# A change to a kernel

A Trainium2 kernel in raw Bass. Each change is traced through the code before it is run; then its result is given, and at the end why.

## The inputs

From the reference program:

~~~python
kernel_name = 'mk_seq_postln_d2_jaxref_r8_3ea232'
~~~

The reference program's inputs, by name, type and shape:

~~~text
L0_attn_x: float32 [4, 512, 256]
L0_attn_wq: float32 [256, 256]
L0_attn_wk: float32 [256, 64]
L0_attn_wv: float32 [256, 64]
L0_attn_wo: float32 [256, 256]
L0_attn_sink: float32 [1, 16, 1, 1]
L0_ffn_w_gate: int8 [256, 1024]
L0_ffn_w_up: int8 [256, 1024]
L0_ffn_w_down: int8 [1024, 256]
L0_ffn_s_gate: float32 [1024]
L0_ffn_s_up: float32 [1024]
L0_ffn_s_down: float32 [256]
L1_attn_w_qkv: float32 [768, 256]
L1_attn_b_qkv: float32 [768]
L1_attn_w_out: float32 [256, 256]
L1_attn_b_out: float32 [256]
L1_ffn_gate_w: float32 [16, 256]
L1_ffn_w1: bfloat16 [16, 176, 256]
L1_ffn_w2: bfloat16 [16, 256, 176]
L1_ffn_w3: bfloat16 [16, 176, 256]
L1_ffn_sw1: bfloat16 [352, 256]
L1_ffn_sw2: bfloat16 [256, 352]
L1_ffn_sw3: bfloat16 [352, 256]
~~~

## The kernel

This version passes the check below. Parts that the changes do not touch are left out, as marked.

~~~python
import numpy as np
import concourse.bass as bass
from concourse import mybir
from contextlib import ExitStack
F32, F32R, BF16 = mybir.dt.float32, mybir.dt.float32r, mybir.dt.bfloat16
I8, I32, U32 = mybir.dt.int8, mybir.dt.int32, mybir.dt.uint32
ALU = mybir.AluOpType
ACT = mybir.ActivationFunctionType
AX = mybir.AxisListType
P = 128
B, T, C = 4, 512, 256
NT, KC = T // P, C // P
H, HD = 16, 16
KVH0 = 4
HALF_WINDOW = 64
NG, GH = 4, 4
NQKV = (C + 2 * KVH0 * HD, 3 * C)
QKH = (H + KVH0, 2 * H)
INTER = 1024
NI = INTER // P
E, I = 16, 176
# ... lines 22 to 24 left out
TOK = B * T
CX = C + 2
TT = B * NT
NS = (2 * TOK + E * (P - 1)) // P
EPS = 1e-5
SCALE = HD ** -0.5
MASKED = -1e30
STACK = 64
SHIFT = 3 * HD
PAIRS = H // 2
# ... lines 35 to 49 left out
PARTS = ([[(0, 0), (1, 192)], [(2, 0), (3, 256)]],
         [[(0, 0)], [(1, 0), (3, 384)], [(2, 0)]])
# ... lines 52 to 57 stand in the diff
MAX_ITEMS = tuple([(t, j) for t in range(NT) for j in range(GH // MAX_HEADS[l][t])] for l in (0, 1))
SUM_BANKS = ((0, 1, 2, 3), (4, 5, 2, 3), (0, 1, 5, 0))
K_BANK = (4, 6)
class Signal:
    def __init__(self, sem, per, primed=0, before=0):
        self.sem, self.per, self.primed, self.before = sem, per, primed, before
# ... lines 64 to 67 left out
STEP_TURNS = (NS - PEELED) // STEPS
def run_steps(eng, step):
    assert PEELED + STEPS * STEP_TURNS == NS
    def straight(q):
        step(q, q % 4, lambda stage: 0 <= q - stage < NS, lambda stage: (q - stage) // 4)
# ... lines 73 to 77 left out
    for q in range(NS, NS + 3):
# ... lines 79 to 87 left out
def build(nc, x, wqkv0, wo0, sink, w_gate, w_up, w_down, s_gate, s_up, s_down,
# ... lines 89 to 96 left out
        sem = ctx.enter_context(nc.semaphore(name))
        return [Signal(sem, sum(raises), 0, sum(raises[:i])) for i in range(len(raises))]
    xs_dram = nc.dram_tensor("slot_x", (NS * P, CX), F32, kind="Internal").ap()
    ys_dram = nc.dram_tensor("token_y", (2 * TOK + 2 * NS * P, C), F32, kind="Internal").ap()
    with ctx:
        ps = ctx.enter_context(nc.psum_tensor("ps", [P, 8, 512], F32))
        ident = sb("ident", [P, P])
        ident_r = sb("ident_r", [P, P], F32R)
        ident_b = sb("ident_b", [P, P], BF16)
        band = sb("band", [P, 256], BF16)
        causal_q = sb("causal_q", [P, P], BF16)
# ... lines 108 to 114 left out
        iota_e = sb("iota_e", [P, E])
        zeros = sb("zeros", [P, C])
        empty = sb("empty", [P, NS, 2])
        tri = sb("tri", [P, P], BF16)
        ones_b = sb("ones_b", [P, P], BF16)
        scan_keep = sb("scan_keep", [P, E, TT])
        ones_e = sb("ones_e", [P, E])
        iota_s = sb("iota_s", [P, NS])
# ... lines 123 to 125 left out
        bout_r = sb("bout_r", [P, C], F32R)
        ones_r = sb("ones_r", [P, P], F32R)
        xT = sb("xT", [P, 2, KC, T], F32R)
        y_tmp = sb("y_tmp", [P, 2, C])
        gw_raw = sb("gw_raw", [P, KC, E])
        gw_s = sb("gw_s", [P, 2, KC, E], F32R)
# ... lines 132 to 138 left out
        wg_sb = sb("wg_sb", [P, KC, INTER], F32R)
        wu_sb = sb("wu_sb", [P, KC, INTER], F32R)
        wd_sb = sb("wd_sb", [P, NI, C], F32R)
# ... lines 142 to 146 left out
        bqkv_r = sb("bqkv_r", [P, 3 * C], F32R)
        q_st = [sb(f"q_st{l}", [P, H, STACK], F32R) for l in (0, 1)]
        kT = sb("kT", [P, H, T], F32R)
        k_st = sb("k_st", [P, H, STACK], F32R)
        v_aug = [v_aug0, sb("v_aug1", [P, NT, H, 32])]
        wqkv_s, wo_s = [wqkv0_s, wqkv1_s], [wo0_s, wo1_s]
# ... lines 153 to 175 left out
        w_raw = [sb(f"w_raw{i}", [P, KC, n]) for i, n in enumerate((NQKV[0], C, NQKV[1], C))]
        bias_raw = sb("bias_raw", [P, 4 * C])
# ... lines 178 to 234 left out
        w_in = [signal(f"w_in{i}", 0) for i in range(4)]
        consts_in = signal("consts_in", 0)
        w_int8 = signal("w_int8", 0)
        made = signal("made", 0)
        w_hi = signal("w_hi", 0)
        w_lo = signal("w_lo", 0)
# ... lines 241 to 249 left out
        bias_in, bias_split = signal("bias_in", 0), signal("bias_split", 0)
# ... lines 251 to 267 left out
        zero_x = signal("zero_x", 0)
        shared_in = signal("shared_in", 0)
        w13_in, w2_in, gw_in = signal("w13_in", 0), signal("w2_in", 0), signal("gw_in", 0)
        gw_split = signal("gw_split", 0)
# ... lines 272 to 287 left out
        empty_in = signal("empty_in", 0)
        tok_in = signal("tok_in", 0)
        back = w13_sb[:].rearrange("p e k n -> p (e k n)")[:, 0:TT * 2 * C].bitcast(F32).rearrange("p (t k c) -> p t k c", t=TT, k=2)
        block = ctx.enter_context(nc.Block())
# ... lines 292 to 301 stand in the diff
                        sp.wait_ge(*sh_out[l].at(b, g + 1))
                        for parity in (0, 1):
                            sp.dma_start(qT[STACK * parity + SHIFT:STACK * parity + SHIFT + 1, 2 * g:2 * g + 2, :].bitcast(F32),
                                         shift_row[parity:GH:2, g % 2, :].bitcast(F32)).then_inc(sh_row[g][l].sem, 16)
# ... lines 306 to 311 stand in the diff
            def load(q, r):
                if not (isinstance(q, int) and q < 4):
                    sp.wait_ge(xs_tr.sem, q - 3)
                    sp.wait_ge(dst_put.sem, q - 3)
                sp.dma_start(xs_sb[:, r, :], xs_dram.rearrange("(s p) c -> s p c", p=P)[q]).then_inc(xs_in[r].sem, 16)
            sp.wait_ge(scattered.sem, 16 * 2 * TT)
            for q in range(4):
                load(q, q)
            for m in range((NS - 4) // 4):
                for r in range(4):
                    load(m * 4 + (4 + r), r)
            for q in range(4 + (NS - 4) // 4 * 4, NS):
                load(q, q % 4)
            y_rows = ys_dram[0:2 * TOK, :].rearrange("(t p k) c -> p t k c", p=P, k=2)
            for r in range(4):
                sp.wait_ge(ys_kept[r].sem, 16 * len(range(r, NS, 4)))
            for g in range(0, B, 2):
                sp.dma_start(back[:, g * NT:(g + 1) * NT, :, :], y_rows[:, g * NT:(g + 1) * NT, :, :]).then_inc(back_in[g].sem, 16)
            for g in range(B):
                sp.wait_ge(y_norm.sem, (g + 1) * NT)
                sp.dma_start(out[g].rearrange("(t p) c -> p t c", p=P), y_all[:, g * NT:(g + 1) * NT, :]).then_inc(y_out.sem, 16)
            sp.wait_ge(y_out.sem, 16 * B)
        @block.gpsimd
        def _(pool):
            n_made = [0]
            def then(ins):
                n_made[0] += 1
                ins.then_inc(made.sem, 1)
                pool.wait_ge(made.sem, n_made[0])
            pool.wait_ge(start_dve.sem, 1)
            pool.iota(empty[:, :, 0], pattern=[[2 * P, NS]], base=2 * TOK, channel_multiplier=2,
                      allow_small_or_imprecise_dtypes=True).then_inc(empty_in.sem, 1)
            pool.iota(x_all[:, :, C], pattern=[[2 * P, TT]], base=0, channel_multiplier=2,
                      allow_small_or_imprecise_dtypes=True).then_inc(tok_in.sem, 1)
# ... lines 346 to 391 stand in the diff
                if t >= 1:
                    pool.wait_ge(*roped[0].at(b, t))
                cos = rot[:, t, 0, :].unsqueeze(1).to_broadcast([P, nh, HD])
# ... lines 395 to 397 left out
                pool.tensor_copy(v_aug[0][:, t, :, 0:HD],
# ... lines 399 to 403 left out
            def batch(b, last):
# ... lines 405 to 409 left out
                for l in (0, 1):
# ... lines 411 to 416 left out
                    for g in range(NG):
                        for p, part in enumerate(PARTS[l]):
# ... lines 419 to 422 left out
                            for kt, col in part:
                                q0, n = key_tile_queries(l, kt)
                                for lo_q, hi_q, base, sign in unseen(l, kt):
                                    sel = prob[:, buf, :, col + lo_q - q0:col + hi_q - q0]
                                    ins = pool.affine_select(out=sel, in_=sel, compare_op=ALU.is_ge, fill=0.0, base=base,
                                                             pattern=[[0, GH], [sign, hi_q - lo_q]], channel_multiplier=-sign)
# ... lines 429 to 437 left out
                    if l == 0:
                        for m in range(NI):
                            pool.wait_ge(*f_hi.at(b, m + 1))
                            pool.tensor_tensor(out=fT[:, 1, m, :], in0=fuse_sb[:, m % 2, :],
                                               in1=fT[:, 0, m, :].bitcast(F32), op=ALU.subtract).then_inc(f_lo.sem, 1)
# ... lines 443 to 448 stand in the diff
            pool.wait_ge(zero_x.sem, 32)
            pool.wait_ge(slotted.sem, 1)
            pool.wait_ge(tok_in.sem, 1)
            for t in range(TT):
                for k in (0, 1):
                    pool.indirect_dma_start(out=xs_dram, out_offset=bass.IndirectOffsetOnAxis(ap=slot[:, t, k:k + 1], axis=0),
# ... lines 455 to 461 left out
            for m in range((NS - 3) // 4):
                for i in range(4):
                    store(m * 4 + (3 + i), (3 + i) % 4)
            for t in range(0, TT, 2):
                pool.wait_ge(y_var.sem, t + 2)
                pool.tensor_tensor(out=rstd2[:, t:t + 2], in0=mv2[:, t:t + 2, 1], in1=neg_half[:].to_broadcast([P, 2]),
# ... lines 468 to 496 stand in the diff
                               ps[:, bank0 + t % 2, 0:C].rearrange("p (k q) -> p k q", k=KC),
                               ACT.Copy).then_inc(hi[n].sem, 1)
            def logits_out(turn):
                act.wait_ge(*logits.at(turn, 1))
                act.activation(logit_all[:, turn * NT:(turn + 1) * NT, :], ps[:, 0, 0:NT * E].rearrange("p (t e) -> p t e", e=E), ACT.Copy).then_inc(logit_kept.sem, 1)
            def head_step(b, k):
                if k < NT:
                    split_hi(b, "x0", k, bank0=0)
                if 1 <= k <= NT:
                    act.wait_ge(*qkv[0].at(b, k))
                    act.activation(qkv_tile(0, k - 1), ps[:, 2, 0:NQKV[0]], ACT.Copy).then_inc(qkv_out.sem, 1)
            def stack(b, l, t):
# ... lines 509 to 512 left out
                act.activation(q_st[l][:, :, 0:2 * HD].rearrange("p h (r d) -> p h r d", r=2),
                               q.unsqueeze(2).to_broadcast([P, H, 2, HD]), ACT.Copy).then_inc(st_hi[l].sem, 1)
                if t >= 1:
                    act.wait_ge(*k_tr[l].at(b, t))
                nk = QKH[l] - H
                k = rot_tile(l, t)[:, C:C + nk * HD].rearrange("p (h d) -> p h d", d=HD)
                if l == 1:
                    kd = k_st[:, :, 0:4 * HD].rearrange("p h (r d) -> p h r d", r=2)[:, :, :, 0:HD]
                    act.activation(kd, k.unsqueeze(2).to_broadcast([P, H, 2, HD]), ACT.Copy).then_inc(st_hi[l].sem, 1)
                else:
                    kk = k_st[:, 0:2 * KVH0, :].rearrange("p (h r) s -> p h r s", r=2)
                    kb = k.unsqueeze(2).to_broadcast([P, KVH0, 2, HD])
                    act.activation(kk[:, :, :, 0:HD], kb, ACT.Copy)
                    act.activation(kk[:, :, :, 2 * HD:3 * HD], kb, ACT.Copy).then_inc(st_hi[l].sem, 1)
                if t >= 1:
                    stack_out(b, l, t - 1)
            def stack_out(b, l, t):
                act.wait_ge(*q_tr[l].at(b, t + 1))
                act.activation(qT[:, :, t * P:(t + 1) * P], ps[:, 2:4, :].rearrange("p a (n q) -> p (a n) q", q=P),
                               ACT.Copy).then_inc(q_out[l].sem, 1)
                n_blk = (KVH0, PAIRS)[l]
                act.wait_ge(*k_tr[l].at(b, t + 1))
                act.activation(kT[STACK:P, 1:2 * n_blk:2, t * P:(t + 1) * P],
                               ps[STACK:P, K_BANK[l]:K_BANK[l] + 2, :].rearrange("p a (n q) -> p (a n) q", q=P)[:, 0:n_blk, :],
                               ACT.Copy).then_inc(k_odd[l].sem, 1)
            def batch(b, last):
# ... lines 539 to 544 stand in the diff
                            act.wait_ge(*qkv[1].at(b, t + 1))
                            act.activation(v_aug[1][:, t, :, 0:HD], ps[:, (1, 5)[t % 2], 0:C].rearrange("p (h d) -> p h d", d=HD),
                                           ACT.Copy).then_inc(v_put[1].sem, 1)
                            stack(b, 1, t)
                        stack_out(b, 1, NT - 1)
                    def shift_out(g):
# ... lines 551 to 553 left out
                        act.activation(shift_row[:, g % 2, :], ps[0:GH, 7, :], ACT.Copy).then_inc(sh_out[l].sem, 1)
                    def oT_copy(g):
                        act.wait_ge(*pv[l].at(b, (g + 1) * n_parts))
                        if g >= 1:
# ... lines 558 to 563 stand in the diff
                            for t in (2 * s, 2 * s + 1):
                                split_hi(b - 1, "x3", t, bank0=4)
# ... lines 566 to 594 left out
                for m in range(NI):
# ... lines 596 to 600 left out
                    if m >= 1:
                        act.wait_ge(*fused.at(b, m))
                        act.activation(fT[:, 0, m - 1, :], fuse_sb[:, (m - 1) % 2, :], ACT.Copy).then_inc(f_hi.sem, 1)
                act.wait_ge(*fused.at(b, NI))
                act.activation(fT[:, 0, NI - 1, :], fuse_sb[:, (NI - 1) % 2, :], ACT.Copy).then_inc(f_hi.sem, 1)
                load_table(1, ACT.Exp)
                attention(1)
                if not last:
                    for t in range(NT):
                        stack(b + 1, 0, t)
# ... lines 611 to 628 stand in the diff
            for t in range(NT):
                split_hi(B - 1, "x3", t, bank0=4)
# ... lines 631 to 634 left out
            def shared_in_hi(t):
                act.wait_ge(xg_tr.sem, t + 1)
                act.activation(xgT[:, 0, :, t % 4 * P:(t % 4 + 1) * P],
                               ps[:, (2, 7)[t % 2], 0:C].rearrange("p (k q) -> p k q", k=KC), ACT.Copy).then_inc(xg_hi.sem, 1)
            shared_in_hi(0)
            shared_in_hi(1)
            for u in range(U + 1):
# ... lines 642 to 646 left out
                if u >= 1:
                    act.wait_ge(sh_htr.sem, u)
                    act.activation(hT[:, (u - 1) % 2, 0, :, :],
                                   ps[0:IH, 3 + (u - 1) % 2, 0:2 * P].rearrange("p (k q) -> p k q", k=2),
                                   ACT.Copy).then_inc(sh_hhi.sem, 1)
                if u < U:
                    if u == 0:
                        act.wait_ge(slotted.sem, 1)
                    act.activation(diag_w[:, u // 2, u % 2, :], ident[:], ACT.Copy,
                                   scale=topw_all[:, u // 2, u % 2:u % 2 + 1]).then_inc(diag_put.sem, 1)
            def scalar_step(q, r, on, before):
                if on(0):
                    act.wait_ge(xs_tr.sem, q + 1)
                    act.activation(xsT[:, r % 2, 0, :, :], ps[:, 3 + r % 2, 0:C].rearrange("p (k n) -> p k n", k=KC),
                                   ACT.Copy).then_inc(xs_hi.sem, 1)
# ... lines 662 to 664 left out
                if on(2):
                    act.wait_ge(e_htr.sem, q - 1)
                    act.activation(hT[:, (r - 2) % 2, 0, :, :], ps[0:IH, 5 + (r - 2) % 2, 0:2 * P].rearrange("p (k n) -> p k n", k=2),
                                   ACT.Copy).then_inc(e_hhi.sem, 1)
            run_steps(act, scalar_step)
            y_rows = ys_dram[0:2 * TOK, :].rearrange("(t p k) c -> p t k c", p=P, k=2)
            for r in range(4):
                act.wait_ge(ys_kept[r].sem, 16 * len(range(r, NS, 4)))
# ... lines 673 to 675 left out
            for t in range(TT):
                act.wait_ge(y_shift.sem, t // 2 + 1)
                act.activation(y_all[:, t, :], ps[:, t % 8, 0:C], ACT.Identity, bias=shift2[:, t:t + 1],
# ... lines 679 to 696 stand in the diff
                dve.tensor_tensor(out=xT[:, 1, :, t * P:(t + 1) * P],
                                  in0=ps[:, bank0 + t % 2, 0:C].rearrange("p (k q) -> p k q", k=KC),
                                  in1=xT[:, 0, :, t * P:(t + 1) * P].bitcast(F32),
                                  op=ALU.subtract).then_inc(lo[n].sem, 1)
            def rope(b, l, t):
# ... lines 702 to 714 left out
                for a in (0, 1):
                    dve.tensor_tensor(out=dst_[:, :, :, a], in0=src[:, :, :, 1 - a],
                                      in1=sin[:, :, a].unsqueeze(1).to_broadcast([P, nh, HD // 2]), op=ALU.mult
                                      ).then_inc(sined[l].sem, 1)
                if l == 1:
                    cos = rot[:, t, 0, :].unsqueeze(1).to_broadcast([P, nh, HD])
# ... lines 721 to 730 left out
            def stack(b, l, t):
# ... lines 732 to 735 left out
                dve.tensor_tensor(out=q_st[l][:, :, 2 * HD:3 * HD], in0=q, in1=q_st[l][:, :, 0:HD].bitcast(F32),
                                  op=ALU.subtract).then_inc(st_lo[l].sem, 1)
                dve.wait_ge(*st_hi[l].at(b, 2 * t + 2))
                k = rot_tile(l, t)[:, C:C + nk * HD].rearrange("p (h d) -> p h d", d=HD)
                if l == 1:
                    dve.tensor_tensor(out=k_st[:, :, HD:2 * HD], in0=k, in1=k_st[:, :, 0:HD].bitcast(F32),
                                      op=ALU.subtract).then_inc(st_lo[l].sem, 1)
                else:
                    kk = k_st[:, 0:2 * KVH0, :].rearrange("p (h r) s -> p h r s", r=2)
                    dve.tensor_tensor(out=kk[:, :, :, HD:2 * HD], in0=k.unsqueeze(2).to_broadcast([P, KVH0, 2, HD]),
                                      in1=kk[:, :, :, 0:HD].bitcast(F32), op=ALU.subtract).then_inc(st_lo[l].sem, 1)
# ... lines 747 to 759 left out
            def batch(b, last):
                steps = [0]
                def then(ins, carrier=False):
                    steps[0] += 1
                    ins.then_inc(dve_step.sem, 1)
                    dve.wait_ge(*dve_step.at(b, steps[0]))
                    if carrier:
                        dve.memset(carry[:, 0:1], 0.0)
# ... lines 768 to 791 left out
                def scale_tile(i, t):
                    dve.wait_ge(*rstd_done[i].at(b, t + 1))
                    dve.tensor_scalar(out=x_tile(b, t), in0=x_tile(b, t), scalar1=mv[:, t, 0:1],
                                      scalar2=rstd[:, t:t + 1], op0=ALU.subtract, op1=ALU.mult).then_inc(normed[i].sem, 1)
                def attention(l):
# ... lines 797 to 804 left out
                    def normalise(g):
# ... lines 806 to 809 left out
                        dve.tensor_tensor(
                            out=o_sb[:, :, g * GH * HD:(g + 1) * GH * HD].rearrange("p t (h d) -> p t h d", d=HD),
                            in0=o4[:, :, :, 0:HD], in1=rden[:].unsqueeze(3).to_broadcast([P, NT, GH, HD]),
# ... lines 813 to 839 left out
                for m in range(NI):
                    dve.wait_ge(*silued.at(b, m + 1))
                    dve.wait_ge(*upped.at(b, m + 1))
                    if m >= 2:
                        dve.wait_ge(*f_lo.at(b, m - 1))
# ... lines 845 to 870 stand in the diff
            for t in range(NT):
                split_lo(B - 1, "x3", t, bank0=4)
# ... lines 873 to 889 left out
            for s in (0, 1):
                ins = dve.tensor_tensor(out=hot_all[:, :, s, :], in0=iota_e[:].unsqueeze(1).to_broadcast([P, TT, E]),
                                        in1=idxf[:, :, s:s + 1].to_broadcast([P, TT, E]), op=ALU.is_equal)
            after(ins)
            dve.tensor_tensor(out=topw_all[:], in0=top8[:, :, 0:2], in1=tsum[:].unsqueeze(2).to_broadcast([P, TT, 2]), op=ALU.mult)
# ... lines 895 to 897 left out
            after(dve.tensor_tensor_scan(out=tile_inc[:].rearrange("p e t -> p (e t)"), data0=scan_keep[:].rearrange("p e t -> p (e t)"),
# ... lines 899 to 902 left out
            after(dve.tensor_tensor_scan(out=room_inc[:], data0=ones_e[:], data1=room[:], initial=0.0, op0=ALU.mult, op1=ALU.add))
# ... lines 904 to 908 left out
            for s in (0, 1):
                ins = dve.tensor_tensor(out=pos_hot[:, :, s, :], in0=pos[:], in1=hot_all[:, :, s, :], op=ALU.mult)
# ... lines 911 to 919 left out
            def shared_in_lo(t):
                dve.wait_ge(xg_hi.sem, t + 1)
                dve.tensor_tensor(out=xgT[:, 1, :, t % 4 * P:(t % 4 + 1) * P],
                                  in0=ps[:, (2, 7)[t % 2], 0:C].rearrange("p (k q) -> p k q", k=KC),
                                  in1=xgT[:, 0, :, t % 4 * P:(t % 4 + 1) * P].bitcast(F32),
                                  op=ALU.subtract).then_inc(xg_lo.sem, 1)
            shared_in_lo(0)
            shared_in_lo(1)
            for u in range(U + 2):
# ... lines 929 to 934 left out
                if 1 <= u <= U:
                    dve.wait_ge(sh_hhi.sem, u)
                    dve.tensor_tensor(out=hT[:, (u - 1) % 2, 1, :, :],
                                      in0=ps[0:IH, 3 + (u - 1) % 2, 0:2 * P].rearrange("p (k q) -> p k q", k=2),
                                      in1=hT[:, (u - 1) % 2, 0, :, :].bitcast(F32), op=ALU.subtract).then_inc(sh_hlo.sem, 1)
# ... lines 940 to 944 left out
            def vector_step(q, r, on, before):
                if on(0):
                    dve.wait_ge(xs_hi.sem, q + 1)
                    dve.tensor_tensor(out=xsT[:, r % 2, 1, :, :], in0=ps[:, 3 + r % 2, 0:C].rearrange("p (k n) -> p k n", k=KC),
                                      in1=xsT[:, r % 2, 0, :, :].bitcast(F32), op=ALU.subtract).then_inc(xs_lo.sem, 1)
# ... lines 950 to 955 left out
                if on(2):
                    dve.wait_ge(e_hhi.sem, q - 1)
                    dve.tensor_tensor(out=hT[:, (r - 2) % 2, 1, :, :], in0=ps[0:IH, 5 + (r - 2) % 2, 0:2 * P].rearrange("p (k n) -> p k n", k=2),
                                      in1=hT[:, (r - 2) % 2, 0, :, :].bitcast(F32), op=ALU.subtract).then_inc(e_hlo.sem, 1)
# ... lines 960 to 970 left out
            for t in range(TT):
# ... lines 972 to 976 left out
                for pair in ([t // 2 - 1] if t % 2 and t >= 3 else []) + ([t // 2] if t == TT - 1 else []):
                    dve.wait_ge(y_rstd.sem, pair + 1)
                    dve.scalar_tensor_tensor(out=shift2[:, 2 * pair:2 * pair + 2], in0=mv2[:, 2 * pair:2 * pair + 2, 0], scalar=-1.0,
# ... lines 980 to 987 stand in the diff
                    pe.matmul(ps[:, bank, :], ident_b[:], idle_b[:], start=True, stop=True)
            def split_tr(b, n, src, ready, t, bank0=6):
# ... lines 990 to 993 left out
                for k in range(KC):
                    ins = pe.transpose(ps[:, bank0 + t % 2, k * P:(k + 1) * P], src[:, t, k * P:(k + 1) * P], ident[:])
                ins.then_inc(tr[n].sem, 1)
            def product(dst, t, w, c0, n, bias=None):
                for i, (a, w_part) in enumerate(EXACT):
                    for k in range(KC):
                        ins = pe.matmul(dst, xT[:, a, k, t * P:(t + 1) * P], w[:, w_part, k, c0:c0 + n],
                                        start=(i + k == 0), stop=(bias is None and i == 2 and k == KC - 1))
                if bias is not None:
                    ins = pe.matmul(dst, ones_r[:], bias[:, c0:c0 + n], start=False, stop=True)
                return ins
            def head_step(b, k):
                if k < NT:
                    split_tr(b, "x0", x_all[:, b * NT:(b + 1) * NT, :], x0_in.at(b, 16), k, bank0=0)
                if 1 <= k <= NT:
# ... lines 1009 to 1011 left out
                    product(ps[:, 2, 0:NQKV[0]], k - 1, wqkv_s[0], 0, NQKV[0]).then_inc(qkv[0].sem, 1)
            def x3_tr(turn, t):
                split_tr(turn, "x3", x_all[:, turn * NT:(turn + 1) * NT, :], None, t, bank0=4)
            def router(turn):
                for t in range(NT):
                    for i, (a, w_part) in enumerate(EXACT):
                        for k in range(KC):
                            ins = pe.matmul(ps[:, 0, t * E:(t + 1) * E], xT[:, a, k, t * P:(t + 1) * P], gw_s[:, w_part, k, :],
# ... lines 1020 to 1042 left out
            def batch(b, last):
                def attention(l):
                    n_parts, n_items = len(PARTS[l]), len(MAX_ITEMS[l])
                    if l == 1:
                        split_tr(b, "x2", x_all[:, b * NT:(b + 1) * NT, :], normed[1].at(b, NT - 1), NT - 2)
                        for t in range(NT):
# ... lines 1049 to 1056 left out
                            product(ps[:, bank + 1, 0:256], t, wqkv_s[1], 512, 256, bqkv_r).then_inc(qkv[1].sem, 1)
# ... lines 1058 to 1065 left out
                    def raw_item(g, i):
# ... lines 1067 to 1073 left out
                        dst = ps[:, bank, 0:mh * n].rearrange("p (h n) -> p h n", n=n)
# ... lines 1075 to 1122 left out
                    def shift_tr(s):
# ... lines 1124 to 1128 left out
                        for t in range(NT):
                            ins = pe.matmul(ps[0:GH, 7, t * P:(t + 1) * P], negmax[:, t, (s - 1) * GH:s * GH], ident_r[:],
# ... lines 1131 to 1160 left out
                                x3_tr(b - 1, t)
                    for part in range(NG * n_parts - (PV_LAG + GH - 1) // GH, NG * n_parts):
# ... lines 1163 to 1168 stand in the diff
                        pe.wait_ge(*lo[name].at(b, t + 1))
                        if l == 0 and t == 0 and b >= 1:
# ... lines 1171 to 1174 left out
                        product(ps[:, bank, 0:C], t, wo_s[l], 0, C, (None, bout_r)[l]).then_inc(proj[l].sem, 1)
# ... lines 1176 to 1179 left out
                    if l == 1 and not last:
                        keep_clock(6, IDLE_TAIL)
                        stack_tr(b + 1, 0, NT - 1)
                        keep_clock(6, IDLE_TAIL)
# ... lines 1184 to 1186 left out
                pe.wait_ge(w_int8.sem, 48)
                keep_clock(0, IDLE_FFN)
                pe.wait_ge(*lo["x1"].at(b, NT))
                for m in range(NI):
                    for w, bank0, sig, free in ((wg_sb, 0, gated, silued), (wu_sb, 2, upped, fused)):
# ... lines 1192 to 1198 left out
                for t in range(NT):
                    for m in range(NI):
                        if t == 0:
                            pe.wait_ge(*f_lo.at(b, m + 1))
                        for part in (0, 1):
                            ins = pe.matmul(ps[:, SUM_BANKS[1][t], 0:C], fT[:, part, m, t * P:(t + 1) * P], wd_sb[:, m, :],
                                            start=(m + part == 0), stop=(m == NI - 1 and part == 1))
                    ins.then_inc(down.sem, 1)
# ... lines 1207 to 1220 stand in the diff
            pe.wait_ge(*normed[2].at(B - 1, NT))
            for t in range(NT):
# ... lines 1223 to 1225 left out
            def sh_input(t):
                if t >= 2:
                    pe.wait_ge(xg_lo.sem, t - 1)
                for k in range(KC):
                    ins = pe.transpose(ps[:, (2, 7)[t % 2], k * P:(k + 1) * P], x_all[:, t, k * P:(k + 1) * P], ident[:])
# ... lines 1231 to 1235 left out
            pe.matmul(ps[:, 5, 0:TT * E], tri[:], all_chosen, start=True, stop=True)
            pe.matmul(ps[:, 6, 0:TT * E], ones_b[:], all_chosen, start=True, stop=True).then_inc(counted.sem, 1)
# ... lines 1238 to 1291 left out
            def tensor_step(q, r, on, before):
# ... lines 1293 to 1310 left out
                if on(2):
# ... lines 1312 to 1314 left out
                    for k in (0, 1):
                        ins = pe.transpose(ps[0:IH, 5 + (r - 2) % 2, k * P:(k + 1) * P], h_sb[:, (r - 2) % 2, k * IH:(k + 1) * IH], ident[:])
# ... lines 1317 to 1334 left out
            pe.wait_ge(e_y.sem, NS)
            for t in range(TT):
                if t >= 8:
                    pe.wait_ge(y_norm.sem, t - 7)
                pe.matmul(ps[:, t % 8, 0:C], ident[:], y_all[:, t, :], start=True, stop=False)
                if t % NT == 0:
# ... lines 1341 to 1347 stand in the diff
    g = {n: np.asarray(v) for n, v in inputs.items()}
    a = {
        "x": g["L0_attn_x"],
        "wqkv0": np.concatenate([g["L0_attn_wq"], g["L0_attn_wk"], g["L0_attn_wv"]], 1),
        "wo0": g["L0_attn_wo"], "sink": g["L0_attn_sink"].reshape(H),
        "w_gate": np.ascontiguousarray(g["L0_ffn_w_gate"]).view(np.int32), "w_up": np.ascontiguousarray(g["L0_ffn_w_up"]).view(np.int32), "w_down": np.ascontiguousarray(g["L0_ffn_w_down"]).view(np.int32),
# ... lines 1354 to 1375 left out
~~~

## The check

Each version is built for the chip and then run in the instruction-level simulator with its race detector on. The run must end, and the outputs must be finite and agree with the reference within bounds. A version can fail by a data race, a semaphore race, a deadlock, NaN or inf, wrong values, a read of memory that it has not written, or a refusal by the build. The simulator fills memory that was never written with NaN and refuses most reads of bytes that still belong to an earlier tile.

## Change 1, to the kernel above

~~~diff
--- before.py
+++ after.py
@@ -52,6 +52,7 @@
 PART_COLS = tuple([sum(key_tile_queries(l, kt)[1] for kt, _ in part) for part in PARTS[l]] for l in (0, 1))
 PROB_BUFS = 3
 IDLE_HEAD, IDLE_TAIL, IDLE_FFN = 10, 4, 4
+IDLE_LOAD, IDLE_IN_HEAD, IDLE_IN_STACK = 8, 2, 4
 PV_LAG = 6
 SHIFT_AT = 2
 MAX_HEADS = tuple([min(GH, 512 // query_tile_keys(l, t)[1]) for t in range(NT)] for l in (0, 1))
@@ -292,10 +293,10 @@
         @block.sync
         def _(sp):
             raw = (wqkv0, wo0, wqkv1, wo1)
-            for i in range(4):
-                sp.dma_start(w_raw[i][:], raw[i].rearrange("(k p) n -> p k n", p=P)).then_inc(w_in[i].sem, 16)
             x_tiles = x.rearrange("b (t p) c -> b p t c", p=P)
             sp.dma_start(x_all[:, 0:NT, 0:C], x_tiles[0]).then_inc(x0_in.sem, 16)
+            for i in range(1, 4):
+                sp.dma_start(w_raw[i][:], raw[i].rearrange("(k p) n -> p k n", p=P)).then_inc(w_in[i].sem, 16)
             def batch(b, last):
                 for l in (0, 1):
                     for g in range(NG):
@@ -306,6 +307,12 @@
                     if l == 0 and not last:
                         sp.wait_ge(*x0_in.at(b, 16))
                         sp.dma_start(x_all[:, (b + 1) * NT:(b + 2) * NT, 0:C], x_tiles[b + 1]).then_inc(x0_in.sem, 16)
+                    if l == 0 and b == 0:
+                        sp.wait_ge(start_dve.sem, 1)
+                        sp.wait_ge(empty_in.sem, 1)
+                        sp.dma_start(xs_dram.rearrange("(s p) c -> p s c", p=P)[:, :, C:CX], empty[:]).then_inc(zero_x.sem, 16)
+                        sp.dma_start(xs_dram.rearrange("(s p) c -> p s c", p=P)[:, :, 0:C], zeros[:].unsqueeze(1).to_broadcast([P, NS, C])
+                                     ).then_inc(zero_x.sem, 16)
             for b in range(B - 1):
                 batch(b, False)
             batch(B - 1, True)
@@ -346,46 +353,72 @@
             then(pool.memset(ident[:], 0.0))
             then(pool.affine_select(out=ident[:], in_=ident[:], compare_op=ALU.not_equal, fill=1.0, base=0,
                                     pattern=[[-1, P]], channel_multiplier=1))
-            pool.dma_start(wg_sb[:], w_gate.bitcast(I8).rearrange("(k p) n -> p k n", p=P)).then_inc(w_int8.sem, 16)
-            pool.dma_start(wu_sb[:], w_up.bitcast(I8).rearrange("(k p) n -> p k n", p=P)).then_inc(w_int8.sem, 16)
-            pool.dma_start(wd_sb[:], w_down.bitcast(I8).rearrange("(k p) n -> p k n", p=P)).then_inc(w_int8.sem, 16)
-            then(pool.tensor_copy(ident_r[:], ident[:]))
             then(pool.memset(ident_b[:], 0.0))
             then(pool.affine_select(out=ident_b[:], in_=ident_b[:], compare_op=ALU.not_equal, fill=1.0, base=0,
                                     pattern=[[-1, P]], channel_multiplier=1))
+            assert n_made[0] == MADE_IDENT
+            then(pool.tensor_copy(ident_r[:], ident[:]))
+            then(pool.memset(v_aug[0][:], 0.0))
+            then(pool.memset(v_aug[0][:, :, :, HD:HD + 1], 1.0))
+            then(pool.memset(q_st[0][:].bitcast(F32), 0.0))
+            then(pool.memset(k_st[:].bitcast(F32), 0.0))
+            then(pool.memset(k_st[:, :, SHIFT:SHIFT + 3].bitcast(F32), 1.0))
             then(pool.memset(band[:], 0.0))
             then(pool.affine_select(out=band[:], in_=band[:], compare_op=ALU.is_ge, fill=MASKED, base=0,
                                     pattern=[[1, 256]], channel_multiplier=-1))
             then(pool.affine_select(out=band[:], in_=band[:], compare_op=ALU.is_ge, fill=MASKED, base=2 * HALF_WINDOW,
                                     pattern=[[-1, 256]], channel_multiplier=1))
-            then(pool.memset(causal_q[:], 0.0))
-            then(pool.affine_select(out=causal_q[:], in_=causal_q[:], compare_op=ALU.is_ge, fill=MASKED, base=0,
-                                    pattern=[[-1, P]], channel_multiplier=1))
             then(pool.memset(neg_half[:], -0.5))
-            then(pool.memset(scan_keep[:], 1.0))
-            then(pool.memset(scan_keep[:, :, 0:1], 0.0))
-            then(pool.memset(ones_e[:], 1.0))
-            then(pool.memset(ones_b[:], 1.0))
-            then(pool.memset(tri[:], 0.0))
-            then(pool.affine_select(out=tri[:], in_=tri[:], compare_op=ALU.is_ge, fill=1.0, base=0,
-                                    pattern=[[-1, P]], channel_multiplier=1))
-            then(pool.iota(iota_s[:], pattern=[[P, NS]], base=0, channel_multiplier=0,
-                           allow_small_or_imprecise_dtypes=True))
-            then(pool.iota(iota_e[:], pattern=[[1, E]], base=0, channel_multiplier=0,
-                           allow_small_or_imprecise_dtypes=True))
             pool.wait_ge(consts_in.sem, 5 * 16)
             then(pool.tensor_scalar(out=sink4[:], in0=sink4[:], scalar1=1.0 / SCALE, scalar2=None, op0=ALU.mult))
-            for l in (0, 1):
-                then(pool.memset(q_st[l][:].bitcast(F32), 0.0))
             then(pool.tensor_copy(q_st[0][:, :, SHIFT + 1], sink4[:]))
             then(pool.tensor_tensor(out=q_st[0][:, :, SHIFT + 2], in0=sink4[:], in1=q_st[0][:, :, SHIFT + 1].bitcast(F32), op=ALU.subtract))
-            then(pool.memset(k_st[:].bitcast(F32), 0.0))
-            then(pool.memset(ones_r[:].bitcast(F32), 1.0))
-            then(pool.memset(k_st[:, :, SHIFT:SHIFT + 3].bitcast(F32), 1.0))
-            for l in (0, 1):
-                then(pool.memset(v_aug[l][:], 0.0))
-                then(pool.memset(v_aug[l][:, :, :, HD:HD + 1], 1.0))
-            assert n_made[0] == MADE
+            assert n_made[0] == MADE_EARLY
+            pool.dma_start(wg_sb[:], w_gate.bitcast(I8).rearrange("(k p) n -> p k n", p=P)).then_inc(w_int8.sem, 16)
+            pool.dma_start(wu_sb[:], w_up.bitcast(I8).rearrange("(k p) n -> p k n", p=P)).then_inc(w_int8.sem, 16)
+            pool.dma_start(wd_sb[:], w_down.bitcast(I8).rearrange("(k p) n -> p k n", p=P)).then_inc(w_int8.sem, 16)
+            def rest_of_constants():
+                then(pool.memset(causal_q[:], 0.0))
+                then(pool.affine_select(out=causal_q[:], in_=causal_q[:], compare_op=ALU.is_ge, fill=MASKED, base=0,
+                                        pattern=[[-1, P]], channel_multiplier=1))
+                then(pool.memset(q_st[1][:].bitcast(F32), 0.0))
+                then(pool.memset(v_aug[1][:], 0.0))
+                then(pool.memset(v_aug[1][:, :, :, HD:HD + 1], 1.0))
+                then(pool.memset(kT[:, 2 * KVH0:H, :].bitcast(F32), 0.0))
+                then(pool.memset(scan_keep[:], 1.0))
+                then(pool.memset(scan_keep[:, :, 0:1], 0.0))
+                then(pool.memset(ones_e[:], 1.0))
+                then(pool.memset(ones_b[:], 1.0))
+                then(pool.memset(tri[:], 0.0))
+                then(pool.affine_select(out=tri[:], in_=tri[:], compare_op=ALU.is_ge, fill=1.0, base=0,
+                                        pattern=[[-1, P]], channel_multiplier=1))
+                then(pool.iota(iota_s[:], pattern=[[P, NS]], base=0, channel_multiplier=0,
+                               allow_small_or_imprecise_dtypes=True))
+                then(pool.iota(iota_e[:], pattern=[[1, E]], base=0, channel_multiplier=0,
+                               allow_small_or_imprecise_dtypes=True))
+                assert n_made[0] == MADE
+            def rest_of_weights():
+                for i, dst in ((1, wo_s[0]), (2, wqkv_s[1]), (3, wo_s[1])):
+                    pool.wait_ge(w_in[i].sem, 16)
+                    pool.tensor_copy(dst[:, 0, :, :], w_raw[i][:]).then_inc(w_hi.sem, 1)
+                    pool.wait_ge(w_hi.sem, i + 1)
+                    pool.tensor_tensor(out=dst[:, 1, :, :], in0=w_raw[i][:], in1=dst[:, 0, :, :].bitcast(F32),
+                                       op=ALU.subtract).then_inc(w_lo.sem, 1)
+                pool.wait_ge(bias_in.sem, 4 * 16)
+                pool.tensor_copy(bqkv_r[:], bias_raw[:, 0:3 * C]).then_inc(bias_split.sem, 1)
+                pool.tensor_copy(bout_r[:], bias_raw[:, 3 * C:4 * C]).then_inc(bias_split.sem, 1)
+                pool.wait_ge(bias_split.sem, 2)
+                pool.tensor_tensor(out=bqkv_r[32:33, :], in0=bias_raw[32:33, 0:3 * C], in1=bqkv_r[32:33, :].bitcast(F32),
+                                   op=ALU.subtract).then_inc(bias_split.sem, 1)
+                pool.wait_ge(bias_split.sem, 3)
+                pool.tensor_tensor(out=bout_r[32:33, :], in0=bias_raw[32:33, 3 * C:4 * C], in1=bout_r[32:33, :].bitcast(F32),
+                                   op=ALU.subtract).then_inc(bias_split.sem, 1)
+                pool.wait_ge(bias_split.sem, 4)
+                pool.wait_ge(gw_in.sem, 16)
+                pool.tensor_copy(gw_s[:, 0, :, :], gw_raw[:]).then_inc(gw_split.sem, 1)
+                pool.wait_ge(gw_split.sem, 1)
+                pool.tensor_tensor(out=gw_s[:, 1, :, :], in0=gw_raw[:], in1=gw_s[:, 0, :, :].bitcast(F32),
+                                   op=ALU.subtract).then_inc(gw_split.sem, 1)
             def project_rest(b, t):
                 nh, kvh = QKH[0], KVH0
                 pool.wait_ge(*qkv_out.at(b, t + 1))
@@ -443,6 +476,8 @@
                         rstd_of(1)
             for k in range(HEAD_STEPS):
                 head_step(0, k)
+            rest_of_constants()
+            rest_of_weights()
             for b in range(B - 1):
                 batch(b, False)
             batch(B - 1, True)
@@ -468,29 +503,22 @@
                                    op=ALU.pow).then_inc(y_rstd.sem, 1)
         @block.scalar
         def _(act):
+            act.dma_start(w_raw[0][:], wqkv0.rearrange("(k p) n -> p k n", p=P)).then_inc(w_in[0].sem, 16)
             act.dma_start(rot[:], rotary.rearrange("(t p) (a d) -> p t a d", p=P, a=2)).then_inc(consts_in.sem, 16)
             act.dma_start(sink4[:], sink.partition_broadcast(P)).then_inc(consts_in.sem, 16)
             act.dma_start(sg_sb[:], s_gate).then_inc(consts_in.sem, 16)
             act.dma_start(su_sb[:], s_up).then_inc(consts_in.sem, 16)
             act.dma_start(sd_sb[:], s_down.partition_broadcast(P)).then_inc(consts_in.sem, 16)
             act.dma_start(gw_raw[:], gate_w.rearrange("(k p) e -> p k e", p=P)).then_inc(gw_in.sem, 16)
-            dst = (wqkv_s[0], wo_s[0], wqkv_s[1], wo_s[1])
             def load_table(i, func):
                 act.activation(table_out[:, i:i + 1], table_in[:], func)
-            def weights_hi(i):
-                act.wait_ge(w_in[i].sem, 16)
-                act.activation(dst[i][:, 0, :, :], w_raw[i][:], ACT.Copy).then_inc(w_hi.sem, 1)
             act.wait_ge(start_dve.sem, 1)
             load_table(3, ACT.Exp)
             for row in (0, 32):
                 act.dma_start(bias_raw[row:row + 1, 0:3 * C], b_qkv.unsqueeze(0)).then_inc(bias_in.sem, 16)
                 act.dma_start(bias_raw[row:row + 1, 3 * C:4 * C], b_out.unsqueeze(0)).then_inc(bias_in.sem, 16)
-            weights_hi(0)
-            act.wait_ge(start_dve.sem, 1)
-            act.wait_ge(empty_in.sem, 1)
-            act.dma_start(xs_dram.rearrange("(s p) c -> p s c", p=P)[:, :, C:CX], empty[:]).then_inc(zero_x.sem, 16)
-            act.dma_start(xs_dram.rearrange("(s p) c -> p s c", p=P)[:, :, 0:C], zeros[:].unsqueeze(1).to_broadcast([P, NS, C])
-                          ).then_inc(zero_x.sem, 16)
+            act.wait_ge(w_in[0].sem, 16)
+            act.activation(wqkv_s[0][:, 0, :, :], w_raw[0][:], ACT.Copy).then_inc(w_hi.sem, 1)
             def split_hi(b, n, t, bank0=6):
                 act.wait_ge(*tr[n].at(b, t + 1))
                 act.activation(xT[:, 0, :, t * P:(t + 1) * P],
@@ -539,6 +567,8 @@
                 def attention(l):
                     n_parts = len(PARTS[l])
                     if l == 1:
+                        if b == 0:
+                            act.wait_ge(made.sem, MADE)
                         for t in range(NT):
                             split_hi(b, "x2", t)
                         for t in range(NT):
@@ -558,6 +588,9 @@
                             act.wait_ge(*o_tr[l].at(b, g))
                         act.activation(oT[:], ps[:, 6, :], ACT.Copy).then_inc(oT_out[l].sem, 1)
                     for s in range(NG + 2):
+                        if l == 0 and b == 0 and s == 2:
+                            act.wait_ge(w_lo.sem, 4)
+                            act.wait_ge(bias_split.sem, 4)
                         if s == 1:
                             shift_out(0)
                         if l == 0 and s < 2 and b >= 1:
@@ -611,18 +644,11 @@
                     stack_out(b + 1, 0, NT - 1)
             for k in range(HEAD_STEPS):
                 head_step(0, k)
-            act.wait_ge(made.sem, MADE)
+            act.wait_ge(made.sem, MADE_EARLY)
             act.wait_ge(start_dve.sem, 2)
             for t in range(NT):
                 stack(0, 0, t)
             stack_out(0, 0, NT - 1)
-            for i in range(1, 4):
-                weights_hi(i)
-            act.wait_ge(bias_in.sem, 4 * 16)
-            act.activation(bqkv_r[:], bias_raw[:, 0:3 * C], ACT.Copy).then_inc(bias_split.sem, 1)
-            act.activation(bout_r[:], bias_raw[:, 3 * C:4 * C], ACT.Copy).then_inc(bias_split.sem, 1)
-            act.wait_ge(gw_in.sem, 16)
-            act.activation(gw_s[:, 0, :, :], gw_raw[:], ACT.Copy).then_inc(gw_split.sem, 1)
             for b in range(B - 1):
                 batch(b, False)
             batch(B - 1, True)
@@ -679,18 +705,15 @@
                                scale=rstd2[:, t:t + 1]).then_inc(y_norm.sem, 1)
         @block.vector
         def _(dve):
-            dst = (wqkv_s[0], wo_s[0], wqkv_s[1], wo_s[1])
             dve.memset(table_in[:], 0.0)
             dve.memset(idle_b[:], 0.0)
             dve.memset(bias_raw[:], 0.0)
             dve.memset(empty[:], 0.0)
             dve.memset(zeros[:], 0.0).then_inc(start_dve.sem, 1)
-            dve.memset(kT[:].bitcast(F32), 0.0).then_inc(start_dve.sem, 1)
-            def weights_lo(i):
-                dve.wait_ge(w_hi.sem, i + 1)
-                dve.tensor_tensor(out=dst[i][:, 1, :, :], in0=w_raw[i][:], in1=dst[i][:, 0, :, :].bitcast(F32),
-                                  op=ALU.subtract).then_inc(w_lo.sem, 1)
-            weights_lo(0)
+            dve.memset(kT[:, 0:2 * KVH0, :].bitcast(F32), 0.0).then_inc(start_dve.sem, 1)
+            dve.wait_ge(w_hi.sem, 1)
+            dve.tensor_tensor(out=wqkv_s[0][:, 1, :, :], in0=w_raw[0][:], in1=wqkv_s[0][:, 0, :, :].bitcast(F32),
+                              op=ALU.subtract).then_inc(w_lo.sem, 1)
             dve.wait_ge(consts_in.sem, 5 * 16)
             def split_lo(b, n, t, bank0=6):
                 dve.wait_ge(*hi[n].at(b, t + 1))
@@ -845,26 +868,18 @@
                     dve.scalar_tensor_tensor(out=fuse_sb[:, m % 2, :], in0=ps[:, 2 + m % 2, :], scalar=su_sb[:, m:m + 1],
                                              in1=gate_sb[:, m % 2, :], op0=ALU.mult, op1=ALU.mult).then_inc(fused.sem, 1)
                 norm(1, down, sd_sb[:])
+                if b == 0:
+                    dve.wait_ge(made.sem, MADE)
                 attention(1)
                 norm(2, proj[1], None)
                 assert steps[0] == DVE_STEPS, steps[0]
             for k in range(HEAD_STEPS):
                 head_step(0, k)
-            dve.wait_ge(made.sem, MADE)
+            dve.wait_ge(made.sem, MADE_EARLY)
             dve.wait_ge(start_dve.sem, 2)
             for t in range(NT):
                 stack(0, 0, t)
             k_copy(0, 0, NT - 1)
-            for i in range(1, 4):
-                weights_lo(i)
-            dve.wait_ge(bias_split.sem, 2)
-            dve.tensor_tensor(out=bqkv_r[32:33, :], in0=bias_raw[32:33, 0:3 * C], in1=bqkv_r[32:33, :].bitcast(F32),
-                              op=ALU.subtract).then_inc(bias_split.sem, 1)
-            dve.tensor_tensor(out=bout_r[32:33, :], in0=bias_raw[32:33, 3 * C:4 * C], in1=bout_r[32:33, :].bitcast(F32),
-                              op=ALU.subtract).then_inc(bias_split.sem, 1)
-            dve.wait_ge(gw_split.sem, 1)
-            dve.tensor_tensor(out=gw_s[:, 1, :, :], in0=gw_raw[:], in1=gw_s[:, 0, :, :].bitcast(F32),
-                              op=ALU.subtract).then_inc(gw_split.sem, 1)
             for b in range(B - 1):
                 batch(b, False)
             batch(B - 1, True)
@@ -980,8 +995,8 @@
                                              in1=rstd2[:, 2 * pair:2 * pair + 2], op0=ALU.mult, op1=ALU.mult).then_inc(y_shift.sem, 1)
         @block.tensor
         def _(pe):
-            pe.wait_ge(made.sem, 2)
-            pe.wait_ge(w_lo.sem, 1)
+            pe.wait_ge(made.sem, MADE_IDENT)
+            pe.wait_ge(start_dve.sem, 1)
             EXACT = ((0, 0), (0, 1), (1, 0))
             def keep_clock(bank, n):
                 for _ in range(n):
@@ -1163,6 +1178,11 @@
                         pv_part(*divmod(part, n_parts))
                     o_transposes(NG - 1)
                     name = ("o0", "o1")[l]
+                    if l == 0 and b == 0:
+                        pe.wait_ge(w_lo.sem, 4)
+                        pe.wait_ge(gw_split.sem, 2)
+                        pe.wait_ge(bias_split.sem, 4)
+                        pe.wait_ge(made.sem, MADE)
                     for t in range(NT):
                         split_tr(b, name, o_sb, o_put[l].at(b, NG), t)
                     for t in range(NT):
@@ -1207,14 +1227,16 @@
                     if t >= 2:
                         split_tr(b, "x2", x_all[:, b * NT:(b + 1) * NT, :], normed[1].at(b, t - 1), t - 2)
                 attention(1)
+            keep_clock(7, IDLE_LOAD)
             for k in range(HEAD_STEPS):
+                if k == 1:
+                    pe.wait_ge(w_lo.sem, 1)
                 head_step(0, k)
-            pe.wait_ge(made.sem, MADE)
+                keep_clock(7, IDLE_IN_HEAD)
+            pe.wait_ge(made.sem, MADE_EARLY)
             for t in range(NT):
                 stack_tr(0, 0, t)
-            pe.wait_ge(w_lo.sem, 4)
-            pe.wait_ge(gw_split.sem, 2)
-            pe.wait_ge(bias_split.sem, 4)
+                keep_clock(7, IDLE_IN_STACK)
             for b in range(B - 1):
                 batch(b, False)
             batch(B - 1, True)
@@ -1341,7 +1363,7 @@
                     pe.wait_ge(back_in[t // NT].sem, 16)
                 pe.matmul(ps[:, t % 8, 0:C], diag_w[:, t, 0, :], back[:, t, 0, :], start=False, stop=False)
                 pe.matmul(ps[:, t % 8, 0:C], diag_w[:, t, 1, :], back[:, t, 1, :], start=False, stop=True).then_inc(y_sum.sem, 1)
-MADE = 31
+MADE_IDENT, MADE_EARLY, MADE = 4, 17, 31
 _INPUTS = ("x", "wqkv0", "wo0", "sink", "w_gate", "w_up", "w_down", "s_gate", "s_up", "s_down",
            "wqkv1", "b_qkv", "wo1", "b_out", "gate_w", "w13", "w2", "rotary")
 def lay_out(inputs):
~~~

### Trace

1. Hunks in diff order.
- Constants: adds `IDLE_LOAD, IDLE_IN_HEAD, IDLE_IN_STACK = 8, 2, 4`.
- SP: x tile 0 is loaded first, then `w_raw[1..3]`. The two `zero_x` DMAs move here, after layer 0 of batch 0.
- Pool: `ident_b` and the layer-0 constants come early and the int8 loads later. `rest_of_constants` and `rest_of_weights` are new and run after the head steps.
- ACT: it loads `w_raw[0]` and loses `weights_hi(1..3)`, the bias copies and the gw copy. It gains waits on `made`, `w_lo` and `bias_split`.
- DVE: the `kT` memset covers only heads 0 to 7. The subtractions for weights 1..3, the bias and gw are gone, and `MADE_EARLY` and `MADE` waits are placed.
- PE: the start waits change, `keep_clock(7, ...)` is added, and the waits on weights, gw, bias and `MADE` move before the layer-0 projection.
- Counts: `MADE_IDENT, MADE_EARLY, MADE = 4, 17, 31`.

2. Do the asserts hold? `ident` makes 2 and `ident_b` 2, giving 4, as asserted. Then come `ident_r` 5, `v_aug[0]` 6 and 7, `q_st[0]` 8, `k_st` 9 and 10, `band` 11 to 13, `neg_half` 14, `sink4` 15, and `q_st[0]` columns 16 and 17. The total of 17 matches `MADE_EARLY`.

3. The rest: `causal_q` 18 and 19, `q_st[1]` 20, `v_aug[1]` 21 and 22, `kT` 23, `scan_keep` 24 and 25, `ones_e` 26, `ones_b` 27, `tri` 28 and 29, `iota_s` 30, `iota_e` 31. `assert n_made[0] == MADE` holds.

4. The old list also made 31, yet the new one has an extra step, the `kT` memset. Which old step vanished? The old count was ident 2, `ident_r` 3, `ident_b` 5, band 8, causal 10, `neg_half` 11, `scan_keep` 13, `ones_e` 14, `ones_b` 15, `tri` 17, iotas 19, `sink4` 20, two `q_st` 22, two columns 24, `k_st` 25, `ones_r` 26, `k_st` ones 27, `v_aug` 31. The removed line `then(pool.memset(ones_r[:].bitcast(F32), 1.0))` has no added counterpart. `ones_b` and `ones_e` are other tensors, so the totals agree only because one step was added and one lost.

5. Is `ones_r` read? `product` has `pe.matmul(dst, ones_r[:], bias[:, c0:c0 + n], start=False, stop=True)` when `bias is not None`. Layer 1 calls it with `bqkv_r` for `qkv[1]` and with `bout_r` for `proj[1]`. These run for all four batches. `ones_r` is declared by `sb("ones_r", [P, P], F32R)`, and no printed line now writes it. Left-out lines are unchanged. A second writer there would have made the old memset redundant, and none is shown.

6. What does the read give? Never-written bytes are NaN in the simulator. The stationary operand is all NaN, so the bias product is NaN in every output element even where bias rows are zero. It accumulates into the `qkv[1]` bank; ACT copies it to `v_aug[1]` and the queries and keys take it too. The first such matmul is batch 0, layer 1, tile 0.

7. Could anything fail before that point? PE start: `made >= 4` covers `ident` and `ident_b`, and `start_dve >= 1` follows the `idle_b` memset on the DVE queue. The Trainium skill's PSUM page gives VectorE's queue as strict FIFO, and the increment is on the later memset. Idle matmuls write bank 7. The head uses banks 0 to 2, and the printed stack reads use banks 2 to 4. No other engine is shown on bank 7 then.

8. Is `w_hi` a mixed-source semaphore race? ACT raises it to 1; Pool raises it to 2, 3, 4. DVE waits for 1. Pool reaches `rest_of_weights` after head steps whose `project_rest` waits `qkv_out`. That needs PE's `qkv`, which follows `w_lo >= 1` from DVE, itself after `w_hi >= 1`. Pool's increments therefore come later, and the same chain orders `w_lo`.

9. Deadlock? ACT at `s == 2` waits `w_lo >= 4` and `bias_split >= 4`. Pool supplies them before `batch`, in `rest_of_weights`, waiting there on `w_in[1..3]`, `bias_in` 64, `gw_in` 16, ACT's first `w_hi` increment, and its own increments. All those DMAs are issued before ACT's batch: SP issues the weights first, ACT the others. No cycle.

10. `zero_x` on SP: `start_dve` and `empty_in` are waited, and both DMAs raise `zero_x` to 32. Pool waits 32 before its scatters. SP issues them in batch 0, well before the scatter.

11. `kT`: DVE zeroes blocks 0 to 7 and Pool blocks 8 to 15. Layer 0's `stack_out` writes `1:2 * n_blk:2` with `n_blk = 4`, odd blocks 1 to 7. Layer 1 on ACT and DVE follows `made >= MADE`, so Pool's half is ordered. `causal_q`'s readers are left out; `PARTS[0]` has 192-wide pieces, which points to the band layer, so layer 1 would be its reader, after PE's `MADE` wait.

12. Projection weights: `wo_s[0]` is read after PE's `w_lo >= 4`; `bqkv_r` and `bout_r` follow `bias_split >= 4`, and `gw_s` follows `gw_split >= 2`. Whether `prob` or other left-out buffers overlay `w_raw` cannot be seen, and no fault is charged there.

13. Weighing: synchronization traced so far closes, and the builder's counts agree. The missing `ones_r` initialisation is certain on every schedule and is met at the first layer-1 biased product. Its root is an unwritten read, but since such bytes are filled with NaN rather than refused, the expected first symptom is NaN in the layer-1 QKV result. The nearest alternative is that it is reported as an unwritten read.

Verdict before the run: it produces NaN or inf (chance of passing: 3 in 100).

### Result

The version read memory that it had not written, or went out of bounds.

~~~text
RuntimeError: Attempt to read data for sbuf tensor ones_r (id: 31) accessed memory that's uninitialized
~~~

## Trying a fix

Steps 4 and 5 found this fault: the `ones_r` memset was dropped, so `product` reads unwritten bytes. The message names that tensor, with id 31 and not a count. `rest_of_constants` suits the repair, since PE waits for `MADE` before layer 1; the total must become 32.

~~~diff
--- before.py
+++ after.py
@@ -388,4 +388,5 @@
                 then(pool.memset(scan_keep[:], 1.0))
                 then(pool.memset(scan_keep[:, :, 0:1], 0.0))
+                then(pool.memset(ones_r[:].bitcast(F32), 1.0))
                 then(pool.memset(ones_e[:], 1.0))
                 then(pool.memset(ones_b[:], 1.0))
@@ -1364,5 +1365,5 @@
                 pe.matmul(ps[:, t % 8, 0:C], diag_w[:, t, 0, :], back[:, t, 0, :], start=False, stop=False)
                 pe.matmul(ps[:, t % 8, 0:C], diag_w[:, t, 1, :], back[:, t, 1, :], start=False, stop=True).then_inc(y_sum.sem, 1)
-MADE_IDENT, MADE_EARLY, MADE = 4, 17, 31
+MADE_IDENT, MADE_EARLY, MADE = 4, 17, 32
 _INPUTS = ("x", "wqkv0", "wo0", "sink", "w_gate", "w_up", "w_down", "s_gate", "s_up", "s_down",
            "wqkv1", "b_qkv", "wo1", "b_out", "gate_w", "w13", "w2", "rotary")
~~~

The memset returns in its old form, and PE's wait for `made` at `MADE` in batch 0, layer 0 precedes every printed biased `product`. The count becomes 32 in both the assert and the waits, while `MADE_EARLY` stays 17. The remaining risk is a second fault behind the first: a moved write into memory that left-out lines share, or a reader of `ones_r` there that runs earlier. The printed ordering makes a pass likely. Chance of passing: 86 in 100.

The patched version passed the check.

The run confirms that the restored memset and the total of 32 let the check pass; the patched version was not run on a chip. The patch cures the fault: `ones_r` is written again before PE's wait on `MADE` can end. The reordering stays whole, and the waits on `MADE` merely cover one more Pool step. The two edits were run together, so neither is proven alone.

## Why change 1 failed

The deciding rule comes from the check: a plain matmul's read of SBUF bytes that no instruction has written is refused. Before the change, Pool's memset of `ones_r` was counted in `MADE`, and PE waited for that count before its first batch, so layer 1's biased products found 1.0 there.

On a chip (not run), whatever bytes stand in `ones_r` would multiply the bias rows 0 and 32, where the code needs 1.0. The bias terms would be unreliable, so the harm is real.

The trace in hindsight. The cause was right, but the predicted symptom was not. Steps 4 and 5 decided it.

Step 6 is false in "The stationary operand is all NaN, so the bias product is NaN": no product formed, because the read was refused. Step 13 is false in "filled with NaN rather than refused"; its stated alternative, an unwritten read, is what occurred. Step 9's "SP issues the weights first" is inexact: `x_tiles[0]` goes before them, which leaves its no-cycle finding intact.

The recounts 4, 17 and 31 hold. Step 11 partly guessed at the readers of `causal_q`, and step 12 left overlays open. The patched version differs from the failing one in the memset and the count alone, and its pass shows that neither point fails the check.

To carry over. When a change reorders a list of initialisations guarded by a step count, match each removed memset to an added one by tensor name; an equal total can hide one lost and one gained. In this simulator, predict a plain matmul's read of never-written SBUF as refused at the read, before any NaN can spread.
